# A change to a kernel

A Trainium2 kernel in raw Bass for eight cores. Each change is traced through the code before it is run; then its result is given, and at the end why.

## The inputs

From the reference program:

~~~python
kernel_name = 'mk_audio_tower_d2_tok_audfeat512_r4_4fab04'
~~~

The reference program's inputs, by name, type and shape, before any split over the cores:

~~~text
x: float32 [4, 750, 128]
L0_tok_W_z: float32 [128, 128, 2]
L0_tok_b_z: float32 [128]
L0_tok_W_f: float32 [128, 128, 2]
L0_tok_b_f: float32 [128]
L0_tok_W_o: float32 [128, 128, 2]
L0_tok_b_o: float32 [128]
L0_attn_Wqk: float32 [128, 256]
L0_attn_bqk: float32 [256]
L0_attn_Wv: float32 [128, 128]
L0_attn_bv: float32 [128]
L0_attn_Wo: float32 [128, 128]
L0_attn_bo: float32 [128]
L0_attn_rotations: float32 [8, 4, 16]
L0_ffn_router_w: float32 [128, 4]
L0_ffn_router_b: float32 [4]
L0_ffn_enc_w1: float32 [4, 128, 256]
L0_ffn_enc_b1: float32 [4, 256]
L0_ffn_enc_w2: float32 [4, 256, 256]
L0_ffn_enc_b2: float32 [4, 256]
L0_ffn_enc_g: float32 [4, 256]
L0_ffn_enc_beta: float32 [4, 256]
L0_ffn_attn_in_w: float32 [4, 256, 768]
L0_ffn_attn_in_b: float32 [4, 768]
L0_ffn_attn_out_w: float32 [4, 256, 256]
L0_ffn_attn_out_b: float32 [4, 256]
L0_ffn_lstm_wi_f: float32 [4, 256, 1024]
L0_ffn_lstm_wh_f: float32 [4, 256, 1024]
L0_ffn_lstm_b_f: float32 [4, 1024]
L0_ffn_lstm_wi_b: float32 [4, 256, 1024]
L0_ffn_lstm_wh_b: float32 [4, 256, 1024]
L0_ffn_lstm_b_b: float32 [4, 1024]
L0_ffn_sig_w1: float32 [4, 512, 256]
L0_ffn_sig_b1: float32 [4, 256]
L0_ffn_sig_w2: float32 [4, 256, 256]
L0_ffn_sig_b2: float32 [4, 256]
L0_ffn_tan_w1: float32 [4, 512, 256]
L0_ffn_tan_b1: float32 [4, 256]
L0_ffn_tan_w2: float32 [4, 256, 256]
L0_ffn_tan_b2: float32 [4, 256]
L0_ffn_dec_w1: float32 [4, 256, 256]
L0_ffn_dec_b1: float32 [4, 256]
L0_ffn_dec_w2: float32 [4, 256, 128]
L0_ffn_dec_b2: float32 [4, 128]
L0_ffn_dec_g: float32 [4, 128]
L0_ffn_dec_beta: float32 [4, 128]
L1_attn_W_Q: float32 [128, 128]
L1_attn_W_K: float32 [128, 128]
L1_attn_W_V: float32 [128, 128]
L1_ffn_pos_w: float32 [128, 1, 3]
L1_ffn_pos_b: float32 [128]
L1_ffn_qkv_w: float32 [384, 128]
L1_ffn_qkv_b: float32 [384]
L1_ffn_wo_w: float32 [128, 128]
L1_ffn_wo_b: float32 [128]
~~~

## The kernel

This version passes the check below. Parts that the changes do not touch are left out, as marked.

~~~python
from contextlib import ExitStack
import concourse.bass as bass
from concourse import mybir
ALU = mybir.AluOpType
ACT = mybir.ActivationFunctionType
F32 = mybir.dt.float32
F16 = mybir.dt.float16
BF16 = mybir.dt.bfloat16
AX = mybir.AxisListType.X
P = 128
B, T, E = 1, 749, 4
D_EXPERT = 2 * P
BANK = 512
# ... lines 14 to 17 left out
TH = -(-T // 2)
# ... lines 19 to 21 left out
QUAD = 4
# ... lines 23 to 35 left out
S = 107
GATE_COLS = 8
G_GATE, O_GATE = 4, 6
PIECES = ((0, 7), (7, S))
CHUNKS = ((0, TH), (TH, T))
CW = TH
XW = -(-TH // 2)
# ... lines 43 to 49 left out
def end_stage(nc, sems):
    nc.clear_and_free_semaphores(sems)
    nc.all_engine_barrier()
def stage_tok(nc, x, w_tok, b_tok, h_out):
    with ExitStack() as ctx:
        sems = []
        ctx.callback(end_stage, nc, sems)
        sb = lambda n, shape, dt=F32: ctx.enter_context(nc.sbuf_tensor(f"tok_{n}", shape, dt))
        def sem(n):
            sems.append(nc.alloc_semaphore(f"tok_{n}"))
            return sems[-1]
# ... lines 61 to 75 left out
        block = ctx.enter_context(nc.Block())
        @block.sync
        def _(sp):
            sp.dma_start(w_sb[:], w_tok).then_inc(w_loaded, 16)
            sp.dma_start(b_sb[:], b_tok).then_inc(w_loaded, 16)
            for b in range(B):
                sp.dma_start(x_sb[:, b], x[:, b]).then_inc(x_loaded[b], 16)
            for b in range(B):
                sp.wait_ge(step, 4 * b + 4)
                sp.dma_start(h_out[:, b], h_sb[:, b % 2]).then_inc(stored[b % 2], 16)
            sp.wait_ge(stored[0], 16)
        @block.tensor
        def _(pe):
            pe.wait_ge(w_loaded, 32)
            for b in range(B):
                pe.wait_ge(x_loaded[b], 16)
                for g in range(3):
                    if b:
                        pe.wait_ge(gate_out, 3 * (b - 1) + g + 1)
                    for lo, hi in COLS_OF:
                        for tap in range(2):
                            mm = nc.tensor.matmul(g_ps[g][:, lo:hi], w_sb[:, g, tap], x_sb[:, b, lo + tap:hi + tap],
                                                  start=(tap == 0), stop=(tap == 1))
                    mm.then_inc(gate_mm, 1)
        @block.scalar
        def _(act):
            for b in range(B):
                for g in range(3):
                    act.wait_ge(gate_mm, 3 * b + g + 1)
                    if b >= 2 and g == 0:
                        act.wait_ge(step, 4 * (b - 2) + 4)
                    nc.scalar.activation(gate[:, b % 2, g], g_ps[g][:, 0:T], ACT.Tanh if g == 0 else ACT.Sigmoid,
                                         bias=b_sb[:, g:g + 1]).then_inc(gate_out, 1)
        @block.vector
        def _(dve):
            for b in range(B):
                k = b % 2
                dve.wait_ge(gate_out, 3 * b + 3)
                nc.vector.tensor_tensor(fz[:, k], gate[:, k, 1], gate[:, k, 0], ALU.mult).then_inc(step, 1)
                dve.wait_ge(step, 4 * b + 1)
                nc.vector.tensor_tensor(inp[:, k], gate[:, k, 0], fz[:, k], ALU.subtract).then_inc(step, 1)
                dve.wait_ge(step, 4 * b + 2)
                nc.vector.tensor_tensor_scan(cell[:, k], gate[:, k, 1], inp[:, k], 0.0, ALU.mult, ALU.add).then_inc(step, 1)
                dve.wait_ge(step, 4 * b + 3)
                if b >= 2:
                    dve.wait_ge(stored[k], 16 * (b // 2))
                nc.vector.tensor_tensor(h_sb[:, k], gate[:, k, 2], cell[:, k], ALU.mult).then_inc(step, 1)
def stage_norm(nc, name, h_in, n_out, o_in=None, sum_in=None, w_o=None, cols=None, h_out=None, conv=False, pick=None,
               n_half=None, h_half=None):
    with ExitStack() as ctx:
        sems = []
        ctx.callback(end_stage, nc, sems)
        sb = lambda n, shape, dt=F32: ctx.enter_context(nc.sbuf_tensor(f"{name}_{n}", shape, dt))
        def sem(n):
            sems.append(nc.alloc_semaphore(f"{name}_{n}"))
            return sems[-1]
        norm = n_out is not None
        whole = conv or not norm
        pieces = ((0, h_in.shape[-1]),) if whole else ((0, TH), (T - TH, T))
# ... lines 135 to 147 left out
        o_sb = sb("o", [P, N, width])
# ... lines 149 to 161 left out
        h_done = sem("h_done")
# ... lines 163 to 176 left out
        block = ctx.enter_context(nc.Block())
# ... lines 178 to 246 left out
        def _(act):
            if norm:
                act.wait_ge(edge_done, 1)
            def square(b):
                act.wait_ge(d_done, b + 1)
                nc.scalar.activation(sq[:, b], d_sb[:, b], ACT.Square).then_inc(sq_done, 1)
            if norm:
                square(0)
            for b in range(N if norm else 0):
                if b + 1 < N:
                    square(b + 1)
                act.wait_ge(var_mm, b + 1)
                nc.scalar.activation(r_sb[:, b], v_ps[:, 0:width], ACT.Sqrt, bias=eps_sb[:]).then_inc(root_done, 1)
        @block.vector
        def _(dve):
# ... lines 262 to 286 left out
            for b in range(N):
# ... lines 288 to 297 left out
                done = n_done if conv else ready
# ... lines 299 to 317 left out
def stage_qkv(nc, name, src, w_qkv, cols, v_bias, q_parts, k_parts, v_aug, experts, heads, scale, q_src=None):
# ... lines 319 to 324 left out
    QK = 2 * MC
    with ExitStack() as ctx:
        sems = []
        ctx.callback(end_stage, nc, sems)
        sb = lambda n, shape, dt=F32: ctx.enter_context(nc.sbuf_tensor(f"{name}_{n}", shape, dt))
        def sem(n):
            sems.append(nc.alloc_semaphore(f"{name}_{n}"))
            return sems[-1]
# ... lines 333 to 339 left out
        part = sb("part", [P, QK, 3, T], BF16)
# ... lines 341 to 355 left out
        block = ctx.enter_context(nc.Block())
# ... lines 357 to 422 left out
        def _(act):
            for job in range(JOBS):
                for m in range(QK):
                    count = QK * job + m + 1
                    k = m % 2
                    act.wait_ge(whole_done, count + 1)
                    act.wait_ge(part_stored[m], job * 32 + 1)
                    nc.scalar.activation(part[:, m, 0, 0:width(m)], whole[:, k, 0:width(m)], ACT.Copy).then_inc(part_done[0], 1)
                    act.wait_ge(rest_done, count)
                    nc.scalar.activation(part[:, m, 1, 0:width(m)], rest[:, k, 0:width(m)], ACT.Copy).then_inc(part_done[1], 1)
        @block.vector
        def _(dve):
            nc.vector.memset(v_sb[:], 1.0).then_inc(ones_done, 1)
            dve.wait_ge(ones_done, 1)
            for job in range(JOBS):
# ... lines 438 to 444 left out
                for m in range(max(QK, NT)):
                    if m < QK:
                        k = m % 2
                        dve.wait_ge(qk_mm, QK * job + m + 1)
                        nc.vector.tensor_scalar(whole[:, k, 0:width(m)], qk_ps[k][:, 0:width(m)], col_sb[:, e, m:m + 1],
                                                scale if m < MC else 1.0, ALU.add, ALU.mult).then_inc(whole_done, 1)
# ... lines 451 to 460 left out
                    if m < QK:
                        dve.wait_ge(part_done[0], QK * job + m + 1)
                        nc.vector.tensor_tensor(rest[:, k, 0:width(m)], whole[:, k, 0:width(m)], part[:, m, 0, 0:width(m)], ALU.subtract).then_inc(rest_done, 1)
def stage_encode(nc, n_in, w1, w2, cols, e_out):
    D = D_EXPERT
    with ExitStack() as ctx:
        sems = []
        ctx.callback(end_stage, nc, sems)
        sb = lambda n, shape, dt=F32: ctx.enter_context(nc.sbuf_tensor(f"enc_{n}", shape, dt))
        def sem(n):
            sems.append(nc.alloc_semaphore(f"enc_{n}"))
            return sems[-1]
# ... lines 473 to 490 left out
        d_done, sq_done, y_done, h_done = sem("d_done"), sem("sq_done"), sem("y_done"), sem("h_done")
# ... lines 492 to 494 left out
        block = ctx.enter_context(nc.Block())
        @block.sync
        def _(sp):
            sp.dma_start(n_sb[:, 0], n_in[:, 0]).then_inc(n_loaded[0], 16)
            for e in range(E):
                sp.dma_start(w1_sb[:, e], w1[e]).then_inc(w_loaded[e], 16)
                sp.dma_start(w2_sb[:, e], w2[e].rearrange("(k p) n -> p k n", p=P)).then_inc(w_loaded[e], 16)
                sp.dma_start(col_sb[:, e], cols[e]).then_inc(w_loaded[e], 16)
            for b in range(1, B):
                sp.dma_start(n_sb[:, b], n_in[:, b]).then_inc(n_loaded[b], 16)
            for n in range(JOBS):
                sp.wait_ge(h_done, n * 2 + 2)
                sp.dma_start(e_out[n % E].rearrange("c p b t -> p c b t")[:, :, n // E:n // E + 1]
                             .rearrange("p c o t -> p c (o t)"), h_sb[:, n % 2]).then_inc(stored[n % 2], 16)
            for k in range(2):
                sp.wait_ge(stored[k], 16 * (JOBS // 2))
        @block.tensor
        def _(pe):
            pe.wait_ge(const_done, 1)
            def first(e):
# ... lines 515 to 546 left out
            first(0)
            second(0)
            first(1)
            for e in range(JOBS):
# ... lines 551 to 554 left out
                if e + 2 < JOBS:
                    first(e + 2)
        @block.scalar
        def _(act):
# ... lines 559 to 564 left out
            def scaled(e):
                for m in range(2):
                    act.wait_ge(y_done, e * 2 + m + 1)
                    act.wait_ge(stored[e % 2], 16 * (e // 2))
                    nc.scalar.activation(h_sb[:, e % 2, m], x_sb[:, e % 2, m], ACT.Identity, bias=col_sb[:, e % E, 6 + m:7 + m],
                                         scale=col_sb[:, e % E, 4 + m:5 + m]).then_inc(h_done, 1)
            def evacuate(e):
                for m in range(2):
                    act.wait_ge(x_mm, e * 2 + m + 1)
                    if e >= 2:
                        act.wait_ge(h_done, (e - 1) * 2)
# ... lines 576 to 596 left out
        def _(dve):
            nc.vector.memset(eps_sb[:], EPS)
            nc.vector.memset(avg[:], 1.0 / D).then_inc(const_done, 1)
            for e in range(JOBS):
                dve.wait_ge(mean_mm, e + 1)
                for m in range(2):
                    nc.vector.tensor_tensor(x_sb[:, e % 2, m], x_sb[:, e % 2, m], m_ps[:, 0:T], ALU.subtract
# ... lines 604 to 608 left out
                for m in range(2):
                    nc.vector.tensor_tensor(x_sb[:, e % 2, m], x_sb[:, e % 2, m], r_sb[:], ALU.mult).then_inc(y_done, 1)
def stage_lstm_inputs(nc, o_in, sum_in, w_o, w_i, cols, xw, wh, w_mv, half_scale, w_inv):
    D = D_EXPERT
    RAW = 4
    N = 2 * E
    with ExitStack() as ctx:
        sems = []
        ctx.callback(end_stage, nc, sems)
        sb = lambda n, shape, dt=F32: ctx.enter_context(nc.sbuf_tensor(f"xw_{n}", shape, dt))
        def sem(n):
            sems.append(nc.alloc_semaphore(f"xw_{n}"))
            return sems[-1]
        wo_sb = sb("wo", [P, E, 2, D])
        wi_sb = sb("wi", [P, E, 2, 2, 4 * D])
        col_sb = sb("cols", [P, E, 18])
        o_sb = sb("o", [P, 2, 2, XW])
        sum_sb = sb("sum", [P, 2, 2, XW])
        a_sb = sb("a", [P, 2, 2, XW])
        x_sb = sb("x", [P, 2, 2, XW, GATE_COLS])
        twice = sb("twice", [P, E, 18])
        raw = sb("raw", [P, RAW, 2 * 4 * D])
        peak = sb("peak", [P, 2 * E])
        most = sb("most", [P, 2 * E])
        scale = sb("scale", [P, 2 * E])
# ... lines 634 to 642 left out
        raw_loaded = [sem(f"raw_loaded{k}") for k in range(RAW)]
        peak_done, most_done, scale_step, scaled, hi_done, lo_done = (
            sem(n) for n in ("peak_done", "most_done", "scale_step", "scaled", "hi_done", "lo_done"))
        SCALE_STEPS = 5
        stored = [sem(f"stored{k}") for k in range(2)]
        start_from_one(nc, (a_out, stored, x_out,))
        block = ctx.enter_context(nc.Block())
        trips = len(XW_CHUNKS)
# ... lines 651 to 658 stand in the diff
                    lo, hi = XW_CHUNKS[i]
                    sp.dma_start(dst[:, e % 2, c, 0:hi - lo], src[e, 0].rearrange("(c p) t -> c p t", p=P)[c][:, lo:hi]
                                 ).then_inc(o_loaded[e % 2], 16)
        @block.sync
        def _(sp):
# ... lines 664 to 672 left out
            def trip(i, last):
                for e in range(E):
# ... lines 675 to 680 left out
                    for d in range(2):
                        sp.wait_ge(x_out, job * 16 + 8 * d + 8 + 1)
                        lo, hi = XW_CHUNKS[i]
                        sp.dma_start(xw[d, e][:, lo:hi].rearrange("p t g -> p (t g)"),
# ... lines 685 to 687 left out
            for k in range(2):
                sp.wait_ge(stored[k], 32 * half * trips + 1)
        @block.tensor
        def _(pe):
            for i in range(trips):
                lo, hi = XW_CHUNKS[i]
                wide = hi - lo
                def attend(e):
                    pe.wait_ge(w_loaded[e], 48)
                    pe.wait_ge(share_step, (i * E + e) * 2 + 2)
                    for m in range(2):
                        pe.wait_ge(a_out, ((i * E + e - 1) * 2 + m + 1 if e else i * (E * 2)) + 1)
                        for c in range(2):
                            mm = nc.tensor.matmul(a_ps[m][:, 0:wide], wo_sb[:, e, c, m * P:(m + 1) * P],
                                                  o_sb[:, e % 2, c, 0:wide], start=(c == 0), stop=(c == 1))
                        mm.then_inc(a_mm, 1)
                attend(0)
                for e in range(E):
                    job = i * E + e
                    for n in range(16):
                        d, m = divmod(n, 8)
# ... lines 709 to 720 left out
        def put_x(eng, i, e, n):
            d, m = divmod(n, 8)
            job = i * E + e
            eng.wait_ge(x_mm, job * 16 + n + 1)
            if n < 2:
                eng.wait_ge(stored[e % 2], i * (32 * half) + 32 * (e // 2) + 1)
# ... lines 727 to 729 left out
            is_g = G_GATE <= m < O_GATE
            return out, x_ps[n % 4][:, 0:hi - lo], (twice if is_g else col_sb)[:, e, bias:bias + 1], 2.0 if is_g else 1.0
        @block.gpsimd
        def _(pool):
            def load(n):
                if n >= RAW:
                    pool.wait_ge(lo_done, n - RAW + 1)
                pool.dma_start(raw[:, n % RAW], wh[n // E, n % E]).then_inc(raw_loaded[n % RAW], 16)
            pool.wait_ge(a_mm, 2)
            for n in range(RAW):
                load(n)
            for n in range(N):
                if n >= RAW - 1 and n + 1 < N:
                    load(n + 1)
                pool.wait_ge(peak_done, n + 1)
                nc.gpsimd.partition_all_reduce(most[:, n:n + 1], peak[:, n:n + 1], P, bass.bass_isa.ReduceOp.max).then_inc(most_done, 1)
        @block.scalar
        def _(act):
            act.wait_ge(twice_done, 1)
            for i in range(trips):
# ... lines 750 to 759 left out
                for e in range(E):
                    for n in range(16):
                        out, src, bias, scale = put_x(act, i, e, n)
                        nc.scalar.activation(out, src, ACT.Identity, bias=bias, scale=scale).then_inc(x_out, 1)
# ... lines 764 to 766 left out
                        if n == 12 and 2 <= job < N + 2:
                            act.wait_ge(scaled, 3 * (job - 1))
                            whole, high, _ = parts(job - 2)
                            nc.scalar.activation(high, whole, ACT.Copy).then_inc(hi_done, 1)
        @block.vector
        def _(dve):
# ... lines 773 to 775 left out
            def largest(n):
                dve.wait_ge(raw_loaded[n % RAW], 16 * (n // RAW + 1))
                nc.vector.tensor_reduce(peak[:, n:n + 1], raw[:, n % RAW], AX, ALU.max, apply_absolute_value=True).then_inc(peak_done, 1)
            def scales(n):
# ... lines 780 to 789 left out
                for half in range(2):
                    nc.vector.tensor_scalar(half_scale[:, d, half * E + e:half * E + e + 1], own, 0.5, None, ALU.mult).then_inc(scale_step, 1)
                dve.wait_ge(scale_step, base + 5)
                gates = raw[:, n % RAW].rearrange("p (x m c) -> p x m c", m=GATE_COLS, c=32)
                for (m0, m1), doubled in (((0, G_GATE), 1.0), ((G_GATE, O_GATE), 2.0), ((O_GATE, GATE_COLS), 1.0)):
                    nc.vector.tensor_scalar(gates[:, :, m0:m1], gates[:, :, m0:m1], inv, doubled, ALU.mult, ALU.mult).then_inc(scaled, 1)
            def low_parts(n):
                src, hi, lo = parts(n)
                dve.wait_ge(hi_done, n + 1)
                dve.wait_ge(scaled, 3 * n + 3)
                nc.vector.tensor_tensor(lo, src, hi, ALU.subtract).then_inc(lo_done, 1)
            for i in range(trips):
                lo, hi = XW_CHUNKS[i]
                wide = hi - lo
                def share(e):
                    dve.wait_ge(o_loaded[e % 2], i * (64 * half) + 64 * (e // 2 + 1))
                    flat = lambda x: x[:, e % 2, :, 0:wide]
                    nc.vector.reciprocal(flat(sum_sb), flat(sum_sb)).then_inc(share_step, 1)
                    dve.wait_ge(share_step, (i * E + e) * 2 + 1)
                    nc.vector.tensor_tensor(flat(o_sb), flat(o_sb), flat(sum_sb), ALU.mult).then_inc(share_step, 1)
# ... lines 810 to 818 left out
            dve.wait_ge(lo_done, N)
def stage_decode(nc, hist, spare, n_in, h_in, w_s1, w_s2, w_t1, w_t2, w_d1, w_d2, w_r, cols, h_out):
    D = D_EXPERT
    S1, S2, T1, T2, D1, D2, GG, BETA, RB = 0, 2, 4, 6, 8, 10, 11, 12, 13
    with ExitStack() as ctx:
        sems = []
        ctx.callback(end_stage, nc, sems)
        sb = lambda n, shape, dt=F32: ctx.enter_context(nc.sbuf_tensor(f"dec_{n}", shape, dt))
        def sem(n):
            sems.append(nc.alloc_semaphore(f"dec_{n}"))
            return sems[-1]
# ... lines 830 to 866 left out
        SOFT, FIN = 15, 5
        start_from_one(nc, (d_mm, dh_out, fin, g_done, gate_out, hid_out, log_mm, root_done, stored, v_mm, var_mm, x_out, y_mm,))
        block = ctx.enter_context(nc.Block())
        trips = len(CHUNKS)
        half = E // 2
# ... lines 872 to 905 left out
        def _(pe):
# ... lines 907 to 916 left out
            def trip(i, first_trip):
# ... lines 918 to 925 left out
                def first(e, ns):
# ... lines 927 to 987 left out
        def _(act):
# ... lines 989 to 1000 left out
            def trip(i, first_trip):
# ... lines 1002 to 1007 left out
                def hidden(e, ns):
                    job = i * E + e
                    for n in ns:
                        act.wait_ge(u_mm, job * 4 + n + 1)
                        act.wait_ge(v_mm, job * 4 + 1)
                        at = (S1, T1)[n // 2] + n % 2
# ... lines 1014 to 1019 left out
                for e in range(E):
                    job = i * E + e
                    for n in range(4):
                        act.wait_ge(v_mm, job * 4 + n + 2)
                        act.wait_ge(g_done, job * 2 + 1)
                        at = (S2, T2)[n // 2] + n % 2
# ... lines 1026 to 1040 left out
        def _(dve):
# ... lines 1042 to 1076 left out
            def trip(i, first_trip):
                wide = width(i)
                at = i * SOFT
# ... lines 1080 to 1131 left out
def stage_retention(nc, n_in, h_in, w_q, w_k, w_v, decay, h_out):
    TT = [(lo, min(lo + P, T)) for lo in range(0, T, P)]
    NT = len(TT)
    OFF = P * (NT - 1)
    with ExitStack() as ctx:
        sems = []
        ctx.callback(end_stage, nc, sems)
        sb = lambda n, shape, dt=F32: ctx.enter_context(nc.sbuf_tensor(f"ret_{n}", shape, dt))
        def sem(n):
            sems.append(nc.alloc_semaphore(f"ret_{n}"))
            return sems[-1]
# ... lines 1143 to 1159 left out
        block = ctx.enter_context(nc.Block())
        @block.sync
        def _(sp):
            for n, w in enumerate((w_q, w_k, w_v)):
                sp.dma_start(w_sb[:, n], w).then_inc(w_loaded, 16)
            sp.dma_start(dec_sb[:], decay).then_inc(w_loaded, 16)
            for b in range(B):
                sp.dma_start(n_sb[:, b], n_in[:, b]).then_inc(loaded[b], 16)
                sp.dma_start(h_sb[:, b], h_in[:, b]).then_inc(loaded[b], 16)
            for b in range(B):
                sp.wait_ge(ready, b + 1)
                sp.dma_start(h_out[:, b], h_sb[:, b]).then_inc(stored, 16)
            sp.wait_ge(stored, 16 * B)
# ... lines 1173 to 1211 left out
        def _(act):
            for b in range(B):
                for n in range(2):
                    act.wait_ge(qk_mm, 2 * b + n + 1)
                    nc.scalar.copy(qk[:, n], s_ps[n][:, 0:T]).then_inc(qk_out, 1)
                for c, (k0, k1) in enumerate(TT):
                    act.wait_ge(sd_done, NT * b + c + 1)
                    if NT * b + c >= 2:
                        act.wait_ge(a_done, NT * b + c - 1)
                    nc.scalar.activation(sg[0:k1 - k0, c % 2], sd[0:k1 - k0, c % 2], ACT.Sigmoid).then_inc(sg_done, 1)
        @block.vector
        def _(dve):
            for b in range(B):
# ... lines 1225 to 1229 left out
                def weighted(c):
# ... lines 1231 to 1234 left out
                    at = OFF - P * c
# ... lines 1236 to 1249 left out
def stage_softmax_attention(nc, name, q_parts, k_parts, v_aug, o_out, sum_out, units):
    with ExitStack() as ctx:
        sems = []
        ctx.callback(end_stage, nc, sems)
        sb = lambda n, shape, dt=F32: ctx.enter_context(nc.sbuf_tensor(f"{name}_{n}", shape, dt))
        def sem(n):
            sems.append(nc.alloc_semaphore(f"{name}_{n}"))
            return sems[-1]
# ... lines 1258 to 1272 left out
        HALVES = ((0, 375), (375, T))
# ... lines 1274 to 1279 left out
        turned = sem("turned")
# ... lines 1281 to 1310 left out
        block = ctx.enter_context(nc.Block())
# ... lines 1312 to 1358 left out
        def _(pe):
# ... lines 1360 to 1367 left out
            def weigh(k, c, part):
                lo, hi = PARTS[part]
                at = lo + (BANK - HALVES[1][0]) * (part // 2)
# ... lines 1371 to 1376 left out
            def unit(i, k, first, last):
                u = AHEAD * i + k
                g0 = N * u
                for n in range(N):
# ... lines 1381 to 1390 left out
                    key_tile, part = (n - 1) // QUAD - 1, (n - 1) % QUAD
# ... lines 1392 to 1413 left out
        def _(pool):
            nc.gpsimd.memset(k_sb[STACK:ROWS], 1.0).then_inc(ones_done, 1)
        @block.scalar
        def _(act):
            def unit(i, k, first, last):
                u = AHEAD * i + k
                for n in range(N):
                    c, h = divmod(n, QUAD)
                    act.wait_ge(key_ready, N * u + n + 1)
                    if h == 0 and not (first and k == 0 and c < 3):
                        act.wait_ge(summed, len(PARTS) * (TILES * u + c - 2))
                    nc.scalar.activation(probT[0:K_SIZE[c], c % 3, h], ring[(2 * n + 1) % 3][0:K_SIZE[c], 0:T], ACT.Exp
                                         ).then_inc(exp_done, 1)
            trip_kinds(act, unit)
# ... lines 1428 to 1477 left out
def stage_topk_attention(nc, name, q_parts, k_parts, v_aug, o_out, sum_out, ident, units):
    with ExitStack() as ctx:
        sems = []
        ctx.callback(end_stage, nc, sems)
        sb = lambda n, shape, dt=F32: ctx.enter_context(nc.sbuf_tensor(f"{name}_{n}", shape, dt))
        def sem(n):
            sems.append(nc.alloc_semaphore(f"{name}_{n}"))
            return sems[-1]
# ... lines 1486 to 1536 left out
        block = ctx.enter_context(nc.Block())
        pairs = units // 2
        @block.sync
        def _(sp):
# ... lines 1541 to 1552 left out
            for k in range(2):
                sp.wait_ge(o_stored[k], STORES * pairs + 1)
        @block.tensor
        def _(pe):
            pe.wait_ge(const_loaded, 16)
            for i in range(pairs):
# ... lines 1559 to 1570 left out
                def turn(n):
                    pe.wait_ge(sel_done, base + n + 1)
                    for half in range(2):
                        if n >= 1:
                            pe.wait_ge(t_copied[half], base + n)
                        for c in range(3 * half, 3 * half + 3):
                            mm = nc.tensor.transpose(t_ps[half][0:K_SIZE[c], (c - 3 * half) * P:(c - 3 * half + 1) * P],
                                                     prob[:, n % 2, c * P:c * P + K_SIZE[c]], id_sb[:])
                        mm.then_inc(t_ready[half], 1)
                def weigh(m):
                    k, t = divmod(m, Q_TILES)
                    for half in range(2):
                        pe.wait_ge(t_copied[half], base + QUAD * (m + 1))
# ... lines 1584 to 1594 left out
                for n in range(N):
                    if n + 3 < N:
                        logits(n + 3)
                    turn(n)
# ... lines 1599 to 1602 left out
                for half in range(2):
                    pe.wait_ge(t_copied[half], base + N)
                pe.wait_ge(u_copied, ubase + 2 * Q_TILES)
        @block.gpsimd
        def _(pool):
            for i in range(pairs):
                N = 2 * TPU
                base = i * N
                for n in range(N):
                    pool.wait_ge(exp_left_done, base + n + 1)
                    pool.wait_ge(exp_done, base + n + 1)
                    if n >= 2:
                        for half in range(2):
                            pool.wait_ge(t_ready[half], base + n - 1)
                    nc.gpsimd.tensor_tensor(prob[:, n % 2], expo[:, n % 2], expo_left[:, n % 2], ALU.subtract).then_inc(sel_done, 1)
        @block.scalar
        def _(act):
            for i in range(pairs):
                N = 2 * TPU
                base, ubase = i * N, i * (2 * Q_TILES)
                def copy_halves(n):
                    t, h = divmod(n, QUAD)
# ... lines 1625 to 1652 left out
        def _(dve):
            for i in range(pairs):
                N = 2 * TPU
                base, ubase = i * N, i * (2 * Q_TILES)
                def copy_sums(m):
                    k, t = divmod(m, Q_TILES)
# ... lines 1659 to 1667 left out
                def minus_maximum(n):
# ... lines 1669 to 1671 left out
                    nc.vector.tensor_scalar(negmax[:, n % 2:n % 2 + 1], best[:, n % 2, 0, 0:1], -1.0, None, ALU.mult
# ... lines 1673 to 1687 left out
                    dve.wait_ge(second_done, base + n + 1)
                    nc.vector.memset(pause[:, n % 2, 2:3], 0.0)
                    nc.vector.match_replace(left[:, n % 2], best[:, n % 2, 1], left[:, n % 2], TAKEN
                                            ).then_inc(left_done, 1)
                copy_sums(2 * Q_TILES - 2)
# ... lines 1693 to 1705 stand in the diff
        o_sb = sb("o", [P, D, 2 * E])
# ... lines 1707 to 1839 stand in the diff
    def attention(name, src, w, cols, v_bias, experts, heads, scale, own=None):
        units = experts * B * heads // QUAD
        queries = T if own is None else TH
        q = scratch(f"{name}_q", (units, 3, QUAD * HD, queries), BF16)
        k = scratch(f"{name}_k", (units, 3, QUAD * HD, T), BF16)
# ... lines 1845 to 1847 left out
        stage_qkv(nc, f"{name}p", src, w, cols, v_bias, q, k, v, experts, heads, scale, own)
# ... lines 1849 to 1858 left out
    by_expert = lambda pair: [o.rearrange("(e b g) r t -> e b (g r) t", e=E, b=B) for o in pair]
# ... lines 1860 to 1862 left out
    stage_norm(nc, "norm1", h0, n1, *by_batch(o0), a["wo0"], a["cols_o0"], h1)
    enc = scratch("enc", (E, 2, P, B, T))
    stage_encode(nc, n1, a["enc_w1"], a["enc_w2"], a["cols_enc"], enc)
    oe = attention("atte", enc, a["attn_in_w"], a["cols_qkve"], a["bve"], E, 16, 1.0 / 4.0)
    xw = scratch("xw", (2, E, P, T, GATE_COLS))
# ... lines 1868 to 1879 stand in the diff
    stage_retention(nc, n2, h2, a["w_q1"], a["w_k1"], a["w_v1"], a["decay"], h3)
    stage_norm(nc, "norm3", h3, n3, cols=a["cols_o1"], conv=True, pick=a["pick"], n_half=n_own, h_half=h_own)
    o1 = attention("att1", as_source(n3), a["w_qkv1"], a["cols_qkv1"], a["bv1"], 1, 8, float(P) ** -0.5, own=n_own)
    stage_norm(nc, "norm4", h_own.rearrange("p (b t) -> p b t", b=B), None, *by_batch(o1), a["wo1"], a["cols_o1"], out)
def kernel(**inputs):
    import numpy as np
    import concourse.bacc as bacc
    from concourse.bass_utils import run_bass_kernel_spmd as run
    g = {k: np.asarray(v) for k, v in inputs.items()}
    ffn = lambda n: g["L0_ffn_" + n]
    columns = lambda v: v.reshape(-1, P).T
    ecolumns = lambda v: v.reshape(E, -1, P).transpose(0, 2, 1)
    zero = np.zeros((P, 1), np.float32)
    tiles = lambda w: w.reshape(E, 2, P, GATE_COLS, 4, 32).transpose(0, 2, 1, 4, 3, 5).reshape(E, P, -1)
# ... lines 1894 to 1897 left out
    arrays = {
# ... lines 1899 to 1901 left out
        "cols_qkv0": columns(g["L0_attn_bqk"])[None],
        "bv0": g["L0_attn_bv"][None],
        "wo0": g["L0_attn_Wo"],
        "cols_o0": np.concatenate([columns(g["L0_attn_bo"])] + [zero] * 4, axis=1),
# ... lines 1906 to 1921 left out
        "cols_o1": np.concatenate([columns(g["L1_ffn_wo_b"]), columns(g["L1_ffn_pos_b"]), g["L1_ffn_pos_w"][:, 0]], axis=1),
        "w_qkv1": g["L1_ffn_qkv_w"].T[None],
        "cols_qkv1": columns(g["L1_ffn_qkv_b"][:2 * P])[None],
# ... lines 1925 to 1940 left out
    r = run(nc, feeds, core_ids=list(range(CORES)))
    own = [r.results[c]["out"][:, 0].T for c in range(CORES)]
    return np.stack([np.concatenate([own[2 * b], own[2 * b + 1][2 * TH - T:]]) for b in range(BATCHES)])
~~~

## The check

Each version is built for the chip and then run in the instruction-level simulator with its race detector on. The run must end, and the outputs must be finite and agree with the reference within bounds. A version can fail by a data race, a semaphore race, a deadlock, NaN or inf, wrong values, a read of memory that it has not written, or a refusal by the build. The simulator fills memory that was never written with NaN and refuses most reads of bytes that still belong to an earlier tile.

## Change 1, to the kernel above

~~~diff
--- before.py
+++ after.py
@@ -651,8 +651,8 @@
         half = E // 2
         def parts(n):
             d, e = divmod(n, E)
-            pairs = w_mv[:, d, e].rearrange("p k j m w c -> p (k j m) w c")
-            return raw[:, n % RAW].rearrange("p (x c) -> p x c", c=32), pairs[:, :, 0], pairs[:, :, 1]
+            pairs = w_mv[:, d, e].rearrange("p k j w x -> p (k j) w x")
+            return raw[:, n % RAW].rearrange("p (y x) -> p y x", x=GATE_COLS * 32), pairs[:, :, 0], pairs[:, :, 1]
         def put_o(sp, i, e):
             for c in range(2):
                 for dst, src in ((o_sb, o_in), (sum_sb, sum_in)):
@@ -1693,13 +1693,19 @@
                 copy_sums(2 * Q_TILES - 1)
 def stage_lstm(nc, w_mv, half_scale, w_inv, xw, hist):
     SLOT = 16
-    PARTS_IN = 4
+    PARTS_IN = 2
+    WIN = 3 * SLOT
     D = 2
-    PARTS_KEPT = ((0, S - 2), (S - 2, S))
+    N_CHUNKS = T // S
     with ExitStack() as ctx:
+        sems = []
+        ctx.callback(end_stage, nc, sems)
         sb = lambda n, shape, dt=F32: ctx.enter_context(nc.sbuf_tensor(f"lstm_{n}", shape, dt))
-        xw_sb = sb("xw", [P, D, E, S, GATE_COLS])
-        h_st = sb("h_st", [P, D, E, 2 * 32 + 1], F16)
+        def sem(n):
+            sems.append(nc.alloc_semaphore(f"lstm_{n}"))
+            return sems[-1]
+        xw_sb = sb("xw", [P, 2, D, E, S, GATE_COLS])
+        h_st = sb("h_st", [P, D, E * (2 * WIN + 1) + SLOT], F16)
         zt = sb("zt", [P, D, 2, GATE_COLS, (PARTS_IN + 1) * SLOT])
         z_sb = sb("z", [P, D, GATE_COLS * E])
         gates = sb("gates", [P, D, GATE_COLS * E])
@@ -1707,133 +1713,145 @@
         o_scaled = sb("o_scaled", [P, D, 2 * E])
         prod = sb("prod", [P, D, 4 * E])
         tc_sb = sb("tc", [P, D, 2 * E])
-        run = sb("run", [P, D, 2 * E, S])
         z_ps = [ctx.enter_context(nc.psum_tensor(f"lstm_z_ps{d}", [P, BANK], F32)) for d in range(D)]
-        zeroed = nc.alloc_semaphore("lstm_zeroed")
-        flat = [h_st[:, d].rearrange("p e x -> p (e x)") for d in range(D)]
-        stationary = lambda d, e, k: flat[d][:, (2 * e + k) * 32:(2 * e + k + 1) * 32]
-        columns = lambda d, part: (h_st[:, d, :, 0:64].rearrange("p e (k y) -> p e k y", k=2)[:, :, :, part * SLOT]
-                                   .rearrange("p e k -> p k e"))
+        zeroed = sem("zeroed")
+        xw_first = [[sem(f"xw_first{d}_{k}") for k in range(len(PIECES))] for d in range(D)]
+        xw_loaded = [[sem(f"xw_loaded{d}_{k}") for k in range(2)] for d in range(D)]
+        xw_put, z_ready, turned, z_done, o_turned, zo_done, tanh_done, o_done, prod_done, c_done, tc_done, o_ready = (
+            [sem(f"{n}{d}") for d in range(D)]
+            for n in ("xw_put", "z_ready", "turned", "z_done", "o_turned", "zo_done", "tanh_done", "o_done", "prod_done",
+                      "c_done", "tc_done", "o_ready"))
+        hi_done, now_done, lo_done = ([sem(f"{n}{d}") for d in range(D)] for n in ("hi_done", "now_done", "lo_done"))
+        kept = sem("kept")
+        block = ctx.enter_context(nc.Block())
+        def window(d, e, k):
+            return (2 * e + k) * WIN
+        def lo_then_hi(d, e, k):
+            at = window(d, e, k)
+            return h_st[:, d, at:at + 2 * SLOT]
+        def hi_alone(d, e, k):
+            at = window(d, e, k) + SLOT
+            return h_st[:, d, at:at + 2 * SLOT]
+        def columns(d, part):
+            shifted = h_st[:, d, 0:E * (2 * WIN + 1)].rearrange("p (e x) -> p e x", e=E)
+            return shifted[:, :, 0:2 * WIN].rearrange("p e (k y) -> p k e y", k=2)[:, :, :, part * SLOT]
         by_expert = lambda x: x.rearrange("p (k e) -> p k e", e=E)
+        def time(d, j):
+            return j if d == 0 else T - 1 - j
         def slot(d, j):
-            return j if d == 0 else S - 1 - j
-        def slots(d, k):
-            a, b = PIECES[k]
-            return (a, b) if d == 0 else (S - b, S - a)
-        with nc.Block() as block:
-            @block.vector
-            def _(dve):
-                nc.vector.memset(h_st[:], 0.0).then_inc(zeroed, 1)
-                nc.vector.memset(gates[:], 0.0).then_inc(zeroed, 1)
-                dve.wait_ge(zeroed, 2)
-        end_stage(nc, [zeroed])
-        with nc.Fori(0, T // S) as i:
-            sems = []
-            def sem(n):
-                sems.append(nc.alloc_semaphore(f"lstm_{n}"))
-                return sems[-1]
-            xw_loaded = [[sem(f"xw_loaded{d}_{k}") for k in range(len(PIECES))] for d in range(D)]
-            xw_put, z_ready, turned, z_done, o_turned, zo_done, tanh_done, o_done, prod_done, c_done, h_factors, h_done, lo_done = (
-                [sem(f"{n}{d}") for d in range(D)]
-                for n in ("xw_put", "z_ready", "turned", "z_done", "o_turned", "zo_done", "tanh_done", "o_done", "prod_done",
-                          "c_done", "h_factors", "h_done", "lo_done"))
-            kept = sem("kept")
-            first_t = [i * S, i * -S + (T - S)]
-            with nc.Block() as block:
-                @block.sync
-                def _(sp):
-                    for k in range(len(PIECES)):
-                        for d in range(D):
-                            a, b = slots(d, k)
-                            sp.dma_start(xw_sb[:, d, :, a:b], xw[d].rearrange("e p t g -> p e t g")[:, :, bass.ds(first_t[d] + a, b - a)]
-                                         ).then_inc(xw_loaded[d][k], 16)
-                @block.tensor
-                def _(pe):
-                    for j in range(S):
-                        for d in range(D):
-                            if j:
-                                pe.wait_ge(lo_done[d], j)
-                            for e in range(E):
-                                for k in range(2):
-                                    for tile in range(4):
-                                        mm = nc.tensor.matmul(z_ps[d][32 * tile:32 * tile + 32], stationary(d, e, k),
-                                                              w_mv[:, d, e, k, tile].rearrange("p m w c -> p (m w c)"),
-                                                              start=(e == 0 and k == 0), stop=(e == E - 1 and k == 1))
-                            mm.then_inc(z_ready[d], 1)
-                @block.gpsimd
-                def _(pool):
-                    for j in range(S):
-                        for d in range(D):
-                            for k, (start, _) in enumerate(PIECES):
-                                if j == start:
-                                    pool.wait_ge(xw_loaded[d][k], 16)
-                            if j >= 2:
-                                pool.wait_ge(zo_done[d], j - 1)
-                            nc.gpsimd.tensor_copy(zt[:, d, j % 2, :, PARTS_IN * SLOT:PARTS_IN * SLOT + E],
-                                                  xw_sb[:, d, :, slot(d, j)].rearrange("p e m -> p m e")).then_inc(xw_put[d], 1)
-                    for k, (start, end) in enumerate(PARTS_KEPT):
-                        for d in range(D):
-                            a, b = (start, end) if d == 0 else (S - end, S - start)
-                            pool.wait_ge(h_done[d], 2 * end)
-                            for half in range(2):
-                                nc.gpsimd.tensor_tensor(
-                                    hist[:, d, half * E:(half + 1) * E, bass.ds(first_t[d] + a, b - a)],
-                                    run[:, d, half * E:(half + 1) * E, a:b],
-                                    w_inv[:, d * E:(d + 1) * E].rearrange("p (e o) -> p e o", o=1).to_broadcast([P, E, b - a]), ALU.mult
-                                ).then_inc(kept, 1)
-                    pool.wait_ge(kept, 2 * D * len(PARTS_KEPT))
-                @block.scalar
-                def _(act):
-                    for j in range(S):
-                        for d in range(D):
-                            act.wait_ge(z_done[d], j + 1)
-                            nc.scalar.activation(gates[:, d, 0:O_GATE * E], z_sb[:, d, 0:O_GATE * E], ACT.Tanh, scale=0.5
-                                                 ).then_inc(tanh_done[d], 1)
-                            act.wait_ge(zo_done[d], j + 1)
-                            nc.scalar.activation(o_sb[:, d], z_sb[:, d, O_GATE * E:], ACT.Tanh, scale=0.5
-                                                 ).then_inc(o_done[d], 1)
-                            act.wait_ge(c_done[d], j + 1)
-                            nc.scalar.activation(tc_sb[:, d], gates[:, d, O_GATE * E:], ACT.Tanh, scale=0.5).then_inc(h_factors[d], 1)
-                @block.vector
-                def _(dve):
-                    for j in range(S):
-                        for d in range(D):
-                            i_f, g_c = gates[:, d, 0:4 * E], gates[:, d, 4 * E:8 * E]
-                            c = gates[:, d, 6 * E:8 * E]
-                            o, tc = by_expert(o_scaled[:, d]), by_expert(tc_sb[:, d])
-                            now = by_expert(run[:, d, :, slot(d, j)])
-                            def turn(m0, m1):
-                                return nc.vector.transpose(zt[:, d, j % 2, m0:m1, 0:PARTS_IN * SLOT], z_ps[d][:, m0 * 64:m1 * 64])
-                            def total(m0, m1):
-                                terms = zt[:, d, j % 2, m0:m1].rearrange("p m (x n) -> p m n x", n=SLOT)[:, :, 0:E]
-                                return nc.vector.tensor_reduce(z_sb[:, d, m0 * E:m1 * E].rearrange("p (m e) -> p m e", e=E), terms,
-                                                               AX, ALU.add)
-                            if j == 0:
-                                dve.wait_ge(xw_put[d], 1)
-                            dve.wait_ge(z_ready[d], j + 1)
-                            turn(0, O_GATE).then_inc(turned[d], 1)
-                            turn(O_GATE, O_GATE + 1).then_inc(o_turned[d], 1)
-                            dve.wait_ge(turned[d], j + 1)
-                            total(0, O_GATE).then_inc(z_done[d], 1)
-                            turn(O_GATE + 1, GATE_COLS).then_inc(o_turned[d], 1)
-                            dve.wait_ge(o_turned[d], 2 * j + 2)
-                            total(O_GATE, GATE_COLS).then_inc(zo_done[d], 1)
-                            dve.wait_ge(tanh_done[d], j + 1)
-                            nc.vector.scalar_tensor_tensor(prod[:, d], i_f, 1.0, g_c, ALU.add, ALU.mult).then_inc(prod_done[d], 1)
-                            dve.wait_ge(prod_done[d], j + 1)
-                            nc.vector.scalar_tensor_tensor(c, prod[:, d, 2 * E:4 * E], 0.5, prod[:, d, 0:2 * E], ALU.mult, ALU.add
-                                                           ).then_inc(c_done[d], 1)
-                            if j + 1 < S:
-                                dve.wait_ge(xw_put[d], j + 2)
-                            dve.wait_ge(o_done[d], j + 1)
-                            nc.vector.scalar_tensor_tensor(o_scaled[:, d], o_sb[:, d], 1.0, half_scale[:, d], ALU.add, ALU.mult
-                                                           ).then_inc(h_factors[d], 1)
-                            dve.wait_ge(h_factors[d], 2 * j + 2)
-                            nc.vector.tensor_tensor(columns(d, 0), o, tc, ALU.mult).then_inc(h_done[d], 1)
-                            nc.vector.tensor_tensor(now, o, tc, ALU.mult).then_inc(h_done[d], 1)
-                            dve.wait_ge(h_done[d], 2 * j + 2)
-                            nc.vector.tensor_tensor(columns(d, 1), now, columns(d, 0), ALU.subtract).then_inc(lo_done[d], 1)
-            end_stage(nc, sems)
+            return j % S if d == 0 else S - 1 - j % S
+        def pieces(i):
+            return PIECES if i == 0 else ((0, S),)
+        def landed(d, i, piece):
+            return xw_first[d][piece] if i == 0 else xw_loaded[d][i % 2]
+        @block.sync
+        def _(sp):
+            for i in range(N_CHUNKS):
+                for piece, (a, b) in enumerate(pieces(i)):
+                    for d in range(D):
+                        if i >= 2:
+                            sp.wait_ge(xw_put[d], S * (i - 1))
+                        lo, hi = (a, b) if d == 0 else (S - b, S - a)
+                        first = i * S if d == 0 else T - (i + 1) * S
+                        sp.dma_start(xw_sb[:, i % 2, d, :, lo:hi], xw[d].rearrange("e p t g -> p e t g")[:, :, first + lo:first + hi]
+                                     ).then_inc(landed(d, i, piece), 16)
+        @block.tensor
+        def _(pe):
+            pe.wait_ge(zeroed, 2)
+            for j in range(T):
+                for d in range(D):
+                    if j:
+                        pe.wait_ge(hi_done[d], j)
+                    for e in range(E):
+                        for k in range(2):
+                            for tile in range(4):
+                                nc.tensor.matmul(z_ps[d][32 * tile:32 * tile + 32, 0:GATE_COLS * 32], hi_alone(d, e, k),
+                                                 w_mv[:, d, e, k, tile, 1], start=(e == 0 and k == 0), stop=False)
+                    if j:
+                        pe.wait_ge(lo_done[d], j)
+                    for e in range(E):
+                        for k in range(2):
+                            for tile in range(4):
+                                mm = nc.tensor.matmul(z_ps[d][32 * tile:32 * tile + 32, 0:GATE_COLS * 32], lo_then_hi(d, e, k),
+                                                      w_mv[:, d, e, k, tile, 0], start=False, stop=(e == E - 1 and k == 1))
+                    mm.then_inc(z_ready[d], 1)
+        @block.gpsimd
+        def _(pool):
+            def keep(i, d, half):
+                pool.wait_ge(lo_done[d], S * (i + 1))
+                first = i * S if d == 0 else T - (i + 1) * S
+                there = hist[:, d, half * E:(half + 1) * E, first:first + S]
+                nc.gpsimd.tensor_tensor(there, there, w_inv[:, d * E:(d + 1) * E].rearrange("p (e o) -> p e o", o=1).to_broadcast([P, E, S]),
+                                        ALU.mult).then_inc(kept, 1)
+            for j in range(T):
+                for d in range(D):
+                    for piece, (start, _) in enumerate(pieces(j // S)):
+                        if j % S == start:
+                            pool.wait_ge(landed(d, j // S, piece), 16 * max(1, (j // S + 1) // 2))
+                    if j >= 2:
+                        pool.wait_ge(zo_done[d], j - 1)
+                    nc.gpsimd.tensor_copy(zt[:, d, j % 2, :, PARTS_IN * SLOT:PARTS_IN * SLOT + E],
+                                          xw_sb[:, j // S % 2, d, :, slot(d, j)].rearrange("p e m -> p m e")).then_inc(xw_put[d], 1)
+                if j >= S and 3 <= j % S < 7:
+                    d, half = divmod(j % S - 3, 2)
+                    keep(j // S - 1, d, half)
+            for d in range(D):
+                for half in range(2):
+                    keep(N_CHUNKS - 1, d, half)
+            pool.wait_ge(kept, 4 * N_CHUNKS)
+        @block.scalar
+        def _(act):
+            for j in range(T):
+                for d in range(D):
+                    act.wait_ge(z_done[d], j + 1)
+                    nc.scalar.activation(gates[:, d, 0:O_GATE * E], z_sb[:, d, 0:O_GATE * E], ACT.Tanh, scale=0.5
+                                         ).then_inc(tanh_done[d], 1)
+                    act.wait_ge(zo_done[d], j + 1)
+                    nc.scalar.activation(o_sb[:, d], z_sb[:, d, O_GATE * E:], ACT.Tanh, scale=0.5).then_inc(o_done[d], 1)
+                    act.wait_ge(c_done[d], j + 1)
+                    nc.scalar.activation(tc_sb[:, d], gates[:, d, O_GATE * E:], ACT.Tanh, scale=0.5).then_inc(tc_done[d], 1)
+        @block.vector
+        def _(dve):
+            nc.vector.memset(h_st[:], 0.0).then_inc(zeroed, 1)
+            nc.vector.memset(gates[:], 0.0).then_inc(zeroed, 1)
+            dve.wait_ge(zeroed, 2)
+            for j in range(T):
+                for d in range(D):
+                    i_f, g_c = gates[:, d, 0:4 * E], gates[:, d, 4 * E:8 * E]
+                    c = gates[:, d, 6 * E:8 * E]
+                    o, tc = by_expert(o_scaled[:, d]), by_expert(tc_sb[:, d])
+                    now = by_expert(hist[:, d, :, time(d, j)])
+                    def turn(m0, m1):
+                        return nc.vector.transpose(zt[:, d, j % 2, m0:m1, 0:PARTS_IN * SLOT], z_ps[d][:, m0 * 32:m1 * 32])
+                    def total(m0, m1):
+                        terms = zt[:, d, j % 2, m0:m1].rearrange("p m (x n) -> p m n x", n=SLOT)[:, :, 0:E]
+                        return nc.vector.tensor_reduce(z_sb[:, d, m0 * E:m1 * E].rearrange("p (m e) -> p m e", e=E), terms, AX, ALU.add)
+                    if j == 0:
+                        dve.wait_ge(xw_put[d], 1)
+                    dve.wait_ge(z_ready[d], j + 1)
+                    turn(0, O_GATE).then_inc(turned[d], 1)
+                    dve.wait_ge(turned[d], j + 1)
+                    total(0, O_GATE).then_inc(z_done[d], 1)
+                    turn(O_GATE, GATE_COLS).then_inc(o_turned[d], 1)
+                    dve.wait_ge(o_turned[d], j + 1)
+                    total(O_GATE, GATE_COLS).then_inc(zo_done[d], 1)
+                    dve.wait_ge(tanh_done[d], j + 1)
+                    nc.vector.scalar_tensor_tensor(prod[:, d], i_f, 1.0, g_c, ALU.add, ALU.mult).then_inc(prod_done[d], 1)
+                    dve.wait_ge(prod_done[d], j + 1)
+                    nc.vector.scalar_tensor_tensor(c, prod[:, d, 2 * E:4 * E], 0.5, prod[:, d, 0:2 * E], ALU.mult, ALU.add
+                                                   ).then_inc(c_done[d], 1)
+                    if j + 1 < T:
+                        dve.wait_ge(xw_put[d], j + 2)
+                    dve.wait_ge(o_done[d], j + 1)
+                    nc.vector.scalar_tensor_tensor(o_scaled[:, d], o_sb[:, d], 1.0, half_scale[:, d], ALU.add, ALU.mult
+                                                   ).then_inc(o_ready[d], 1)
+                    dve.wait_ge(o_ready[d], j + 1)
+                    dve.wait_ge(tc_done[d], j + 1)
+                    nc.vector.tensor_tensor(columns(d, 1), o, tc, ALU.mult).then_inc(hi_done[d], 1)
+                    nc.vector.tensor_tensor(now, o, tc, ALU.mult).then_inc(now_done[d], 1)
+                    dve.wait_ge(hi_done[d], j + 1)
+                    dve.wait_ge(now_done[d], j + 1)
+                    nc.vector.tensor_tensor(columns(d, 0), now, columns(d, 1), ALU.subtract).then_inc(lo_done[d], 1)
 def audio_tower(nc, a, out):
     def scratch(name, shape, dt=F32):
         return nc.dram_tensor(f"scratch_{name}", list(shape), dt, kind="Internal").ap()
@@ -1868,12 +1886,12 @@
     recurrent = ExitStack()
     with recurrent:
         keep = lambda name, shape, dt=F32: recurrent.enter_context(nc.sbuf_tensor(f"lstm_{name}", shape, dt))
-        w_mv = keep("w_mv", [P, 2, E, 2, 4, GATE_COLS, 2, 32], F16)
+        w_mv = keep("w_mv", [P, 2, E, 2, 4, 2, GATE_COLS * 32], F16)
         half_scale, w_inv = keep("half_scale", [P, 2, 2 * E]), keep("w_inv", [P, 2 * E])
         stage_lstm_inputs(nc, *by_expert(oe), a["attn_out_w"], (a["wi_f"], a["wi_b"]), a["cols_xw"], xw, a["wh"], w_mv, half_scale, w_inv)
         hist = keep("hist", [P, 2, 2 * E, T])
         stage_lstm(nc, w_mv, half_scale, w_inv, xw, hist)
-        spare = w_mv[:].rearrange("p d e k j m w c -> p (d e k j m w c)").bitcast(F32)
+        spare = w_mv[:].rearrange("p d e k j w x -> p (d e k j w x)").bitcast(F32)
         stage_decode(nc, hist, spare, n1, h1, a["sig_w1"], a["sig_w2"], a["tan_w1"], a["tan_w2"], a["dec_w1"], a["dec_w2"],
                      a["router_w"], a["cols_dec"], h2)
     stage_norm(nc, "norm2", h2, n2)
~~~

### Trace

1. Hunks in order.
   - `parts(n)`: `w_mv` views become `p (k j) w x`; `raw` views become rows of 256.
   - `stage_lstm` head: `PARTS_IN` 4→2, `WIN` = 48, `xw_sb` gains a two-deep dim, `h_st` is relaid, `run` is gone, and semaphores belong to the stage.
   - Body: the `Fori` over T // S = 7 trips becomes 749 unrolled steps. Matmuls split into `hi_alone` and `lo_then_hi`. `hist` is written by DVE and scaled in place by `keep`. `h_factors`/`h_done` split into `tc_done`, `o_ready`, `hi_done`, `now_done`.
   - `audio_tower`: `w_mv` shape and the `spare` rearrange.

2. Weights. A raw row has 2048 values ordered (k j m c). `(y x)` with x = 256 gives y = 8 = (k j), x = (m c). `pairs[:, :, 0]` is [P, 8, 256], matching `whole`, so the ACT copy and DVE subtract agree in shape. w = 0 is high and w = 1 is low. `w_mv[:, d, e, k, tile, 1]` is [P, 256], contiguous. Size is 2·4·2·4·2·256·2 = 65,536 B as before, so `spare` keeps its length.

3. `h_st` layout. Row length is 4·97+16 = 404. `columns(d, part)` addresses 97e + 48k + 16·part. `window` is 96e + 48k. So inside its window lo stands at e and hi at 16+e, for e ≤ 3. `lo_then_hi` loads offsets 0..31, giving output row e = lo·Whi and row 16+e = hi·Whi. `hi_alone` loads offsets 16..47, so row e = hi·Wlo and rows 16..31 are zero, provided offsets 32..47 stay zero. Does anything write them? For e=3, k=1 the writes are 339 and 355 in window 336..383, and 32..47 is 368..383: only the memset writes it. The last read ends at 384 < 404. The sum of both rows omits only lo·Wlo, a second-order term.

4. PSUM. Each tile writes `z_ps[d][32*tile:32*tile+32, 0:256]`. Its first matmul, `start=(e == 0 and k == 0)`, is in the `hi_alone` pass; all later ones have `start=False` on the same columns. The Trainium skill's PSUM page says `first_mm` clears the bank in the quadrants written, so four tiles in four quadrants do not clear one another. 256 fp32 fit half a bank. `z_ps[0]` and `z_ps[1]` are separate 2 KiB tensors.

5. Transpose and sum. `turn(0, 6)` reads 192 columns and writes `[P, 6, 32]`; `turn(6, 8)` reads 64 and writes `[P, 2, 32]`. Each m is one 32×32 block per quadrant, so partition 32·tile+c receives its slots. `zt` rows are 48 long: slots 0 and 1 from PSUM, slot 2 at 32:36 from Pool. `total` reads n < 4 of x = 0..2, all written. Before the first sum `xw_put` ≥ 1 is waited; step j waits j+2 for the next step.

6. Does PE at step j overwrite PSUM still being read? It waits `hi_done[d]` ≥ j. DVE issues that `columns(d, 1)` op only after its own waits on `turned` and `o_turned` for step j-1, so both PSUM reads have completed. Closed for every j; at j=0 PE waits `zeroed` 2.

7. Early `hi_alone` loads while DVE writes lo: are they unordered on the same bytes? At step j the loads touch offsets 16..47 of each window, and lo goes to offsets 0..3 of its own window. For window 0 that is elements 16..47 against 0; the next lo is 48, for window 48 against loads 64..95. They are byte-disjoint. Would a detector using bounding ranges object? The old code let Pool read `run[..., 0:105]` while DVE wrote `run` slot 105, with interleaved rows and no order between them, and it passes; that grain is exact enough. The `lo_then_hi` loads wait `lo_done` ≥ j. New hi and lo writes at step j come after DVE waited `z_ready` ≥ j+1, carried by the last matmul; MATMULs complete in program order per the TensorE page.

8. Split semaphores. `tc_done` has ACT as sole source, `o_ready` has DVE. `dve.wait_ge(o_ready[d], j + 1)` and `tc_done` precede both products; `hi_done` and `now_done` precede the subtraction. No semaphore mixes engines. `c` written at j-1 is read as part of `g_c` at j: DVE waited `tc_done`, which ACT raises after `c_done`. `z_sb`, `o_sb` and `prod` are rewritten only after `tanh_done`, `o_done` and `c_done` (through `tc_done`) of the earlier step.

9. xw loads. Seven chunks. SP at i=2 waits `xw_put` ≥ 107, at i=6 ≥ 535: the same buffer's earlier chunk has been copied out. Totals: `xw_loaded[d][0]` gets 16, 32, 48 from i=2,4,6; Pool waits 16·((i+1)//2) = 16, 32, 48. `xw_loaded[d][1]` from i=1,3,5 gives 16, 32, 48 against 16·1, 16·2, 16·3. Could two in-flight DMAs fill one count? i=3 is issued after `xw_put` ≥ 214, hence after Pool met the wait for i=1. Chunk 0 uses its own semaphores: d=1 piece 0 lands slots 100..106, read from 106 down; piece 1 lands 0..99, and j=7 reads 99.

10. `hist`. DVE writes `hist[:, d, :, time(d, j)]`; for d=1 chunk i covers 749-107(i+1) up to 748-107i, equal to `first:first+S`. `keep` waits `lo_done` ≥ 107(i+1), so every write and the subtraction's read of `now` is over. It runs at j%S = 3..6 as (0,0),(0,1),(1,0),(1,1). DVE is then writing other times. Final wait 4·7 = 28 matches 24 + 4 increments. GpSimd has SBUF operands only, and each core reads its own partitions.

11. Deadlock? Pool at j = 107c+3 waits `lo_done` ≥ 107c with `xw_put` already 107c+4, so DVE can reach step 107c+2. Pool's `zo_done` ≥ j-1 trails by two steps; DVE at step j needs put j+2, for which Pool needs `zo_done` ≥ j, from step j-1. At j = 748 DVE skips the put wait. PE's `lo_done` ≥ j comes from the preceding DVE step of the same d. No cycle. Does Pool's `zt` write meet the older `total(0, O_GATE)` of step j-2? That op precedes the one raising `zo_done` in DVE's strict FIFO, where the next op starts after the pipe empties.

12. Space: `w_mv` 65,536 + `hist` 47,936 + `xw_sb` 54,784 + `zt` 6,144 + `h_st` 1,616 + under 2 KiB ≈ 177 KB, against about 208 KiB. Semaphores: 1+4+4+24+6+1 = 40 of the 256 on the core, of which some are reserved. Counts reach 749; the Trainium skill does not give a ceiling. About 95,900 unrolled matmuls make a long build and run, the remaining uncertainty.

13. Weighing: no fault found. The riskiest new access is the `hi_alone` load beside the unfinished lo write, closed by `at = window(d, e, k) + SLOT`, which keeps the bytes disjoint, with `pe.wait_ge(lo_done[d], j)` guarding the other pass. The forecast is that the version passes, with run length as the residual risk.

Verdict before the run: it passes the check (chance of passing: 87 in 100).

### Result

The version passed the check. It also gave the right result on a Trainium2 chip.

## Why change 1 passed

A near version failed with a semaphore race:

~~~text
SemaphoreRace: Pool (I-109495) waits for semaphore $101 lstm_xw_loaded0 >= 16, which can be met by SP (I-10599) (incremented it to 16) and also by SP (I-10603) (incremented it to 48): on hardware the wait may pass after either.
~~~

From that version to this one:

~~~diff
--- before.py
+++ after.py
@@ -1716,7 +1716,9 @@
         z_ps = [ctx.enter_context(nc.psum_tensor(f"lstm_z_ps{d}", [P, BANK], F32)) for d in range(D)]
         zeroed = sem("zeroed")
-        xw_loaded, xw_put, z_ready, turned, z_done, o_turned, zo_done, tanh_done, o_done, prod_done, c_done, tc_done, o_ready = (
+        xw_first = [[sem(f"xw_first{d}_{k}") for k in range(len(PIECES))] for d in range(D)]
+        xw_loaded = [[sem(f"xw_loaded{d}_{k}") for k in range(2)] for d in range(D)]
+        xw_put, z_ready, turned, z_done, o_turned, zo_done, tanh_done, o_done, prod_done, c_done, tc_done, o_ready = (
             [sem(f"{n}{d}") for d in range(D)]
-            for n in ("xw_loaded", "xw_put", "z_ready", "turned", "z_done", "o_turned", "zo_done", "tanh_done", "o_done", "prod_done",
+            for n in ("xw_put", "z_ready", "turned", "z_done", "o_turned", "zo_done", "tanh_done", "o_done", "prod_done",
                       "c_done", "tc_done", "o_ready"))
         hi_done, now_done, lo_done = ([sem(f"{n}{d}") for d in range(D)] for n in ("hi_done", "now_done", "lo_done"))
@@ -1741,12 +1743,10 @@
         def pieces(i):
             return PIECES if i == 0 else ((0, S),)
-        def loads_before(j):
-            i, at = divmod(j, S)
-            done = len(PIECES) - 1 + i
-            return 16 * (done + 1 if i else (2 if at >= PIECES[1][0] else 1))
+        def landed(d, i, piece):
+            return xw_first[d][piece] if i == 0 else xw_loaded[d][i % 2]
         @block.sync
         def _(sp):
             for i in range(N_CHUNKS):
-                for a, b in pieces(i):
+                for piece, (a, b) in enumerate(pieces(i)):
                     for d in range(D):
                         if i >= 2:
@@ -1755,5 +1755,5 @@
                         first = i * S if d == 0 else T - (i + 1) * S
                         sp.dma_start(xw_sb[:, i % 2, d, :, lo:hi], xw[d].rearrange("e p t g -> p e t g")[:, :, first + lo:first + hi]
-                                     ).then_inc(xw_loaded[d], 16)
+                                     ).then_inc(landed(d, i, piece), 16)
         @block.tensor
         def _(pe):
@@ -1786,6 +1786,7 @@
             for j in range(T):
                 for d in range(D):
-                    if j % S == 0 or j == PIECES[1][0]:
-                        pool.wait_ge(xw_loaded[d], loads_before(j))
+                    for piece, (start, _) in enumerate(pieces(j // S)):
+                        if j % S == start:
+                            pool.wait_ge(landed(d, j // S, piece), 16 * max(1, (j // S + 1) // 2))
                     if j >= 2:
                         pool.wait_ge(zo_done[d], j - 1)
~~~

The easiest place to break was the chunk loads. SP issues both pieces of chunk 0 and all of chunk 1 with no wait, since `xw_put` is waited only `if i >= 2`. `landed(d, i, piece)` gives each of these three loads of a direction its own semaphore: `xw_first[d][0]`, `xw_first[d][1]` and `xw_loaded[d][1]`.

Later loads of one parity share a semaphore safely. Chunk 3 waits for `xw_put` 214, after Pool has passed its wait for chunk 1; chunk 4 waits for 321, after Pool has passed its wait for chunk 2. Pool's thresholds, 16, 32 and 48 on each `xw_loaded` semaphore, follow the loads.

The near version put all three loads on `xw_loaded[d]`. The message says that Pool's wait for 16 on `lstm_xw_loaded0` can be met by I-10599, which brings it to 16, or by I-10603, which brings it to 48. These are likely the first piece of chunk 0 and chunk 1 for d = 0: 48 is that semaphore's third load, and I-10603 is four SP instructions after I-10599.

The deciding rule is in the Trainium skill's DMA page: increments of two DMAs in flight on one semaphore can together fill a count before the earlier has landed. The message applies it. The near version on a chip: not run.

The trace in hindsight. The forecast was right. Step 9 decided it: it asked whether two in-flight loads can fill one count and closed it with chunk 3's wait for 214 and chunk 0's own semaphores.

Step 8 names a wait that does not protect one buffer: "`z_sb`, `o_sb` and `prod` are rewritten only after `tanh_done`, `o_done`". `o_done` is raised by ACT's write of `o_sb` and does not cover DVE's read. That read is covered by `o_ready`, which DVE waits for before it raises the next `zo_done`.

Step 11 is false in "the next op starts after the pipe empties": the VectorE page says an op that is not held starts earlier.

The pass settles the doubt about run length in step 12 and the detector's grain in step 7, which rested on an analogy.

To carry over. When a loop with a barrier per trip is unrolled into prefetched loads, list the DMAs that can be in flight before the first wait on their consumer. Check that no two of them share a semaphore whose intermediate count is waited for, unless the later one's increment is ordered after that wait or after the earlier one's increments.
